# A change to a kernel

A Trainium2 kernel in raw Bass. Each change is traced through the code before it is run; then its result is given, and at the end why.

## The inputs

The reference program's inputs, by name, type and shape:

~~~text
x: float32 [128, 512]
src: int32 [2176]
dst: int32 [2176]
L0_gnn_W: float32 [8, 512, 64]
L0_gnn_a: float32 [8, 128, 1]
L0_ffn_r_w1: float32 [512, 128]
L0_ffn_r_b1: float32 [128]
L0_ffn_r_w2: float32 [128, 3]
L0_ffn_r_b2: float32 [3]
L0_ffn_wq0: float32 [512, 512]
L0_ffn_wk0: float32 [512, 512]
L0_ffn_wv0: float32 [512, 512]
L0_ffn_wo0: float32 [512, 512]
L0_ffn_wq1: float32 [512, 512]
L0_ffn_wk1: float32 [512, 256]
L0_ffn_wv1: float32 [512, 256]
L0_ffn_wo1: float32 [512, 512]
L0_ffn_wq2: float32 [512, 512]
L0_ffn_wk2: float32 [512, 64]
L0_ffn_wv2: float32 [512, 64]
L0_ffn_wo2: float32 [512, 512]
L1_gnn_norm1_g: float32 [512]
L1_gnn_norm1_b: float32 [512]
L1_gnn_norm2_g: float32 [512]
L1_gnn_norm2_b: float32 [512]
L1_gnn_W_conv: float32 [512, 512]
L1_gnn_b_conv: float32 [512]
L1_gnn_Wq: float32 [512, 512]
L1_gnn_Wk: float32 [512, 512]
L1_gnn_Wv: float32 [512, 512]
L1_gnn_Wo: float32 [512, 512]
L1_gnn_proj: float32 [256, 64]
L1_ffn_w_q: float32 [512, 512]
L1_ffn_keys: float32 [8, 256, 2, 32]
L1_ffn_weight_down_embed: float32 [2048, 512]
L1_ffn_weight_up_embed: float32 [2048, 512]
L2_gnn_virt_h: float32 [1, 512]
L2_gnn_virt_edge_index: int32 [2, 1]
L2_gnn_Wq: float32 [512, 512]
L2_gnn_Wk: float32 [512, 512]
L2_gnn_Wv: float32 [512, 512]
L2_gnn_bn_gamma: float32 [512]
L2_gnn_bn_beta: float32 [512]
L2_ffn_gate_Wk: float32 [512, 512]
L2_ffn_gate_bk: float32 [512]
L2_ffn_expert_queries: float32 [8, 512]
L2_ffn_Wqkv: float32 [8, 1536, 512]
L2_ffn_bqkv: float32 [8, 1536]
L2_ffn_Wo: float32 [8, 512, 512]
L2_ffn_bo: float32 [8, 512]
L2_ffn_g1: float32 [8, 512]
L2_ffn_be1: float32 [8, 512]
L2_ffn_W1: float32 [8, 64, 512]
L2_ffn_bf1: float32 [8, 64]
L2_ffn_W2: float32 [8, 512, 64]
L2_ffn_bf2: float32 [8, 512]
L2_ffn_g2: float32 [8, 512]
L2_ffn_be2: float32 [8, 512]
L3_gnn_W1: float32 [512, 512]
L3_gnn_b1: float32 [512]
L3_gnn_W2: float32 [512, 512]
L3_gnn_b2: float32 [512]
L3_gnn_W3: float32 [512, 512]
L3_gnn_b3: float32 [512]
L3_ffn_router_w: float32 [512, 8]
L3_ffn_router_b: float32 [8]
L3_ffn_Wi: float32 [8, 512, 2048]
L3_ffn_Wh: float32 [8, 512, 2048]
L3_ffn_b: float32 [8, 2048]
L3_ffn_Wo: float32 [8, 512, 512]
L3_ffn_bo: float32 [8, 512]
~~~

## The kernel

This version passes the check below. Parts that the changes do not touch are left out, as marked.

~~~python
from contextlib import ExitStack
import concourse.bass as bass
from concourse import mybir
F32 = mybir.dt.float32
BF16 = mybir.dt.bfloat16
I32 = mybir.dt.int32
U32 = mybir.dt.uint32
ALU = mybir.AluOpType
ACT = mybir.ActivationFunctionType
AX = mybir.AxisListType
P = 128
D = 512
CH = D // P
H = 8
DH = D // H
# ... lines 16 to 25 left out
E = 8
# ... lines 27 to 29 left out
BV, BO, G1, BE1, G2 = range(5)
N1G, N1B, N2G, N2B, BCONV, BNG, BNB, GATEB, GCNB1, GCNB2 = range(10)
DENSE_USED = {
    "l0_W": ("gqa_k_projected", 1),
    "perf_wq": ("perf_qk_projected", 1), "perf_wk": ("perf_qk_projected", 1), "perf_wv": ("perf_v_projected", 1),
# ... lines 35 to 41 stand in the diff
SLOTS = 6
STEPS = {
    "gat_tensor_steps": [("gat_h_projected", 1), ("edges_counted", 1), ("gat_s_transposed", 1),
                         ("gat_scored", 1), ("gat_prob_transposed", 2), ("gat_attended", 1)],
    "gat_vector_steps": [("one_hot_ready", 2), ("gat_s_ready", 2), ("gat_a_used", 1), ("gat_lr_ready", 2),
# ... lines 47 to 58 left out
    "gps_vector_steps": [("perf_rows_ready", 1), ("perf_t_scaled", 2), ("perf_t_ready", 1), ("perf_sq_ready", 1),
                         ("perf_kmax_ready", 1), ("perf_kmax_rows_ready", 1), ("perf_bias_ready1", 1),
                         ("perf_qmax_ready", 1), ("perf_bias_ready0", 1), ("perf_features_ready", 2),
                         ("perf_kv_ready", 2), ("perf_q_t_ready0", 1), ("perf_ctx_ready", 1), ("perf_ctx_t_ready0", 1)],
    "gps_scalar_steps": [("perf_v_ready", 1), ("perf_exp_ready", 2), ("conv_h_ready", 1), ("perf_kv_ready_act", 2),
# ... lines 64 to 73 stand in the diff
                            ("lstm_gated_t_ready", 1)],
}
STEP_BASE = {}
for _semaphore, _steps in STEPS.items():
# ... lines 78 to 81 left out
def build(nc, A, out):
    ctx = ExitStack()
    signals = {}
    def sig(name):
        name = STEP_BASE.get(name, (name, 0))[0]
        if name not in signals:
            signals[name] = ctx.enter_context(nc.semaphore(name))
        return signals[name]
    def at(name, value):
        return sig(name), STEP_BASE.get(name, (name, 0))[1] + value
    with ctx:
        def sb(name, shape, dt=F32):
            return ctx.enter_context(nc.sbuf_tensor(name, shape, dt))
        ps = ctx.enter_context(nc.psum_tensor("ps", [P, 8, 512], F32))
# ... lines 96 to 104 left out
        attn_a = erows[:, 0, 0:2, :]
        cols = sb("cols", [P, 10, CH])
        proj_t = sb("proj_t", [P, PERF_M])
        keys_t = sb("keys_t", [P, 2, KEYS])
# ... lines 109 to 114 stand in the diff
        router_b = sb("router_b", [P, E])
        lstm_b = sb("lstm_b", [P, E * 16])
        lstm_hb = sb("lstm_hb", [P, E * 16])
        lstm_bo = sb("lstm_bo", [E, D])
        ident = sb("ident", [P, P])
# ... lines 120 to 139 left out
        y_t = sb("y_t", [P, CH, P])
        z_t = sb("z_t", [P, CH, P])
# ... lines 142 to 147 left out
        ctxv = sb("ctxv", [P, D])
# ... lines 149 to 178 left out
        small = sb("small", [P, 32])
# ... lines 180 to 188 left out
        gate8 = sb("gate8", [P, E])
# ... lines 190 to 216 left out
        def matrix(name, n=D):
            return slot(name)[:, 0:CH * n].rearrange("p (c n) -> p c n", c=CH)
# ... lines 219 to 222 left out
        hd = ctxv[:, :].rearrange("p (g a d) -> p g a d", g=4, a=2)
# ... lines 224 to 235 left out
        def ctx_half(copy, a):
            r = slice(DH * a, DH * a + DH)
            pt = ps[r, a, 0:CH * PERF_N].rearrange("p (c n) -> p c n", c=CH)
            copy(x1_t[r, :, 0:PERF_N], pt)
            return copy(x1_t[r, :, PERF_N:P], pt[:, :, PERF_N - 1:PERF_N].broadcast_to([DH, CH, P - PERF_N]))
# ... lines 241 to 244 left out
        def _(sp):
# ... lines 246 to 262 left out
            def load_l2_rows(e, u):
                sp.dma_start(erows[:, u], A["l2_rows"][e].rearrange("(a r) n -> a r n", a=1)
                             .broadcast_to([P, 5, D])).then_inc(sig(f"l2_rows_landed{u}"), 16)
# ... lines 266 to 270 left out
            sp.dma_start(attn_a, A["gat_a"].rearrange("(a r) n -> a r n", a=1).broadcast_to([P, 2, D])) \
# ... lines 272 to 279 left out
            sp.dma_start(cols[:], A["cols"]).then_inc(sig("params_landed"), 16)
            sp.dma_start(proj_t[0:DH], A["proj_t"]).then_inc(sig("params_landed"), 16)
            sp.dma_start(proj_t[DH:P], A["proj_t"]).then_inc(sig("params_landed"), 16)
            for tile, name in ((keys_t[:], "keys_t"), (bqk[:], "bqk"), (bf1[:], "bf1"), (eq_t[:], "eq_t"),
# ... lines 284 to 286 left out
            sp.dma_start(gcn_b3[:], A["gcn_b3"].broadcast_to([P, D])).then_inc(sig("late_params_landed"), 16)
            sp.dma_start(router_b[:], A["router_b"].broadcast_to([P, E])).then_inc(sig("late_params_landed"), 16)
# ... lines 289 to 347 left out
        def _(pool):
            pool.memset(ident[:], 0.0).then_inc(sig("pool_cleared"), 1)
# ... lines 350 to 354 left out
            pool.affine_select(out=ident[:], in_=ident[:], compare_op=ALU.not_equal, fill=1.0, base=0,
# ... lines 356 to 378 left out
            def pair_sums(k):
                for h in (2 * k, 2 * k + 1):
# ... lines 381 to 384 left out
                    pool.tensor_tensor(peer_all[:, h % 4, :].rearrange("p (i j) -> p i j", i=TOPK),
                                       topv[:, h % 4, :].unsqueeze(2).broadcast_to([P, TOPK, TOPK]),
                                       topif[:, h % 4, :].unsqueeze(1).broadcast_to([P, TOPK, TOPK]), ALU.add) \
                        .then_inc(sig("peer_sum_ready"), 1)
            def diagonal(k):
# ... lines 390 to 392 left out
                pool.tensor_scalar(x1_t[:, 0, :], ident[:], pickinv[:, 2 * k:2 * k + 1], None, ALU.mult) \
# ... lines 394 to 427 left out
        def _(act):
            for tile, name in ((src_i[:], "src"), (dst_i[:], "dst")):
                act.dma_start(tile, A[name]).then_inc(sig("edges_landed"), 16)
            act.preload_act_table(ACT.Exp)
            def layer_norm_t(k):
                for half in range(2):
                    act.wait_ge(*at("y_transposed", 2 * k + half + 1))
                    last = nc.scalar.copy(y_t[:, 2 * half:2 * half + 2, :].rearrange("p c n -> p (c n)"),
                                          ps[:, 7 - half, 0:2 * P])
                last.then_inc(sig("y_t_ready"), 1)
            def exps(scores_max, done, n, scale, halves=range(2)):
                for a in halves:
                    act.wait_ge(*at(scores_max, n * 2 + (a + 1)))
                    for g in range(4):
                        s = 4 * a + g
                        last = nc.scalar.activation(prob[:, s, :], ps[:, 3 + a, g * P:(g + 1) * P], ACT.Exp,
                                                    bias=nmax_s[:, s:s + 1], scale=scale, accum_out=rsum[:, s:s + 1])
# ... lines 445 to 448 left out
            nc.scalar.copy(v[:, 0:D], bank(0)).then_inc(sig("gat_h_ready"), 1)
# ... lines 450 to 452 left out
            for h in range(H):
                if h % 4 == 0:
                    act.wait_ge(*at("gat_max_ready", h // 4 + 1))
                nc.scalar.activation(prob[:, h, :], prob[:, h, :], ACT.Exp, bias=nmax[:, h:h + 1],
                                     accum_out=rsum[:, h:h + 1]).then_inc(sig("gat_prob_ready"), 1)
            act.wait_ge(*at("gat_prob_transposed", 2))
            nc.scalar.copy(prob_t[:, 4:8, :].rearrange("p h n -> p (h n)"), bank(6)).then_inc(sig("gat_prob_t_ready1"), 1)
            act.wait_ge(*at("gat_out_ready", 1))
            nc.scalar.activation(t1[:], ctxv[:], ACT.Exp, bias=small[:, 0:1], accum_out=small[:, 1:2]) \
# ... lines 462 to 464 left out
            nc.scalar.activation(r_p[0:1, 0:3], r_p[0:1, 0:3], ACT.Exp, bias=small[0:1, 0:1], accum_out=small[0:1, 1:2]) \
# ... lines 466 to 469 left out
            for m in range(CH):
                nc.scalar.copy(gqa_wk[:, m].rearrange("p c n -> p (c n)"),
# ... lines 472 to 474 left out
            nc.scalar.copy(qk_t[:, 0:CH, :].rearrange("p c n -> p (c n)"), bank(0)).then_inc(sig("gqa_q_ready"), 1)
            exps("gqa_max_ready", "gqa_exps_ready", 0, DH ** -0.5)
            act.wait_ge(*at("gqa_prob_transposed", 2))
            nc.scalar.copy(prob_t[:, 4:8, :].rearrange("p h n -> p (h n)"), bank(7)).then_inc(sig("gqa_prob_t_ready1"), 1)
            act.wait_ge(*at("gqa_attended", 1))
            nc.scalar.copy(ctx_t[:].rearrange("p c n -> p (c n)"), bank(4)).then_inc(sig("gqa_ctx_t_ready"), 1)
# ... lines 481 to 483 left out
            for a in range(2):
                r = slice(DH * a, DH * a + DH)
                last = nc.scalar.copy(pair_v[r, :, a, 0:DH],
                                      ps[r, 1, :].rearrange("p (g a d) -> p g a d", g=4, a=2)[:, :, a, :])
            last.then_inc(sig("perf_v_ready"), 1)
            for w in (1, 0):
                act.wait_ge(*at(f"perf_bias_ready{w}", 1))
                for g in range(4):
                    last = nc.scalar.activation(wide[:, w, g * PERF_M:(g + 1) * PERF_M],
                                                ps[:, 4 + 2 * w + g // 2, (g % 2) * PERF_M:(g % 2 + 1) * PERF_M],
                                                ACT.Exp, bias=small[:, 16 + 4 * w + g:17 + 4 * w + g])
                last.then_inc(sig("perf_exp_ready"), 1)
            act.wait_ge(*at("conv_h_projected", 1))
            nc.scalar.copy(ctxv[:], bank(3)).then_inc(sig("conv_h_ready"), 1)
            act.wait_ge(*at("perf_kv_done", 1))
            for k in (1, 3):
                nc.scalar.copy(kv_sb[:, k, :], ps[:, KV_BANKS[k], 0:4 * (DH + 1)]).then_inc(sig("perf_kv_ready_act"), 1)
            act.wait_ge(*at("perf_q_transposed", 1))
            nc.scalar.copy(prob_t[:, 4:8, :].rearrange("p h n -> p (h n)"), bank(5)).then_inc(sig("perf_q_t_ready1"), 1)
            act.wait_ge(*at("conv_mixed", 1))
            for c in range(CH):
                last = nc.scalar.activation(ctx_t[:, c, :], ps[:, 3, c * P:(c + 1) * P], ACT.Relu,
                                            bias=cols[:, BCONV, c:c + 1])
            last.then_inc(sig("conv_t_ready"), 1)
            act.wait_ge(*at("perf_ctx_transposed", 1))
            ctx_half(nc.scalar.copy, 1).then_inc(sig("perf_ctx_t_ready1"), 1)
# ... lines 510 to 517 left out
            act.preload_act_table(ACT.Exp)
            def diagonal(k):
                act.wait_ge(*at("peer_inv_ready", k + 1))
                if k:
                    act.wait_ge(*at("peer_head_added", 2 * k))
                nc.scalar.mul(x1_t[:, 1, :], ident[:], pickinv[:, 2 * k + 1:2 * k + 2]).then_inc(sig("peer_diag_ready1"), 1)
            for k in range(H // 2):
                for h in (2 * k, 2 * k + 1):
# ... lines 526 to 531 stand in the diff
            layer_norm_t(4)
            act.wait_ge(*at("exph_q_projected", 1))
            nc.scalar.copy(qk_t[:, 0:CH, :].rearrange("p c n -> p (c n)"), bank(0)).then_inc(sig("exph_q_ready"), 1)
            for a in range(2):
                act.wait_ge(*at("exph_clipped", a + 1))
                nc.scalar.activation(prob[:, 4 * a:4 * a + 4, :], prob[:, 4 * a:4 * a + 4, :], ACT.Exp,
                                     scale=DH ** -0.5).then_inc(sig("exph_exp_ready"), 1)
            act.wait_ge(*at("exph_v_projected", 1))
            nc.scalar.copy(heads_v[:, :, 0:DH], bank_heads(2)).then_inc(sig("exph_v_ready"), 1)
            layer_norm_t(5)
            def q_bias(n):
                act.wait_ge(*at("l2_qk_projected", n * 2 + 1))
                for c in range(CH):
                    last = nc.scalar.activation(qk_t[:, c, :], ps[:, 0, c * P:(c + 1) * P], ACT.Identity,
                                                bias=bqk[:, bass.ds(n * 8 + c, 1)])
                last.then_inc(sig("l2_q_ready"), 1)
            def prob_t_copy(n):
                act.wait_ge(*at("l2_prob_transposed", n * 2 + 2))
                nc.scalar.copy(prob_t[:, 4:8, :].rearrange("p h n -> p (h n)"), bank(6)).then_inc(sig("l2_prob_t_ready1"), 1)
            def expert_act(n, b, has_next, has_second):
                act.wait_ge(*at("l2_attended", n + 1))
                nc.scalar.copy(ctx_t[:].rearrange("p c n -> p (c n)"), bank(b)).then_inc(sig("l2_ctx_t_ready"), 1)
# ... lines 554 to 559 left out
                nc.scalar.copy(x1_t[:].rearrange("p c n -> p (c n)"), bank(7)).then_inc(sig("l2_x1_t_ready"), 1)
                act.wait_ge(*at("l2_h1_projected", n + 1))
                nc.scalar.activation(h1_t[0:F2, :], ps[0:F2, 7, 0:P], ACT.Gelu, bias=bf1[:, bass.ds(n, 1)]) \
                    .then_inc(sig("l2_h1_ready"), 1)
                if has_next and not has_second:
                    prob_t_copy(n + 1)
                act.wait_ge(*at("l2_h2_projected", n + 1))
                nc.scalar.activation(h2[:], bank(7), ACT.Gelu).then_inc(sig("l2_h2_ready"), 1)
                if has_second:
# ... lines 569 to 582 stand in the diff
            with act.Fori(0, E // 2 - 1) as i:
                for u in range(2):
                    expert_act(i * 2 + u, 7, True, True)
            expert_act(E - 2, 7, True, False)
            expert_act(E - 1, 0, False, False)
            layer_norm_t(6)
            for k in range(3):
                act.wait_ge(*at("gcn_h_projected", 2 * k + 1))
                nc.scalar.copy(ctxv[:, 0:D // 2], ps[:, 0, 0:D // 2]).then_inc(sig("gcn_h_ready0"), 1)
                if k < 2:
                    act.wait_ge(*at("gcn_mixed", 2 * k + 1))
                    for c in range(2):
                        last = nc.scalar.activation(z_t[:, c, :], ps[:, 1, c * P:(c + 1) * P], ACT.Relu,
                                                    bias=cols[:, GCNB1 + k, c:c + 1])
# ... lines 597 to 599 left out
            nc.scalar.activation(gate8[:], gated[:], ACT.Exp, bias=small[:, 0:1]).then_inc(sig("router_exp_ready"), 1)
            def lstm_act(n):
                for j, (tile, bias, scale, first) in enumerate((
# ... lines 603 to 607 left out
                    for c in range(CH):
                        last = nc.scalar.activation(tile[:, c, :], ps[:, j, c * P:(c + 1) * P], ACT.Tanh,
                                                    bias=bias[:, bass.ds(n * 16 + (first + c), 1)], scale=scale)
                    last.then_inc(sig("l3_gate_ready"), 1)
                act.wait_ge(*at("l3_cell_ready", n + 1))
                nc.scalar.activation(prob_t[:, 4:8, :].rearrange("p c n -> p (c n)"), t1[:], ACT.Tanh, scale=0.5) \
# ... lines 614 to 617 left out
        def _(pe):
            def weights(name):
                pe.wait_ge(*at(f"dense_landed{DENSE.index(name) % SLOTS}", landed[name]))
            def keep_clock(b, times=8):
                for _ in range(times):
                    pe.matmul(ps[:, b, 3 * P:4 * P], ident[:], ident[:], start=True, stop=True)
            def layer_norm_transpose(k):
                for half in range(2):
                    pe.wait_ge(*at("y_ready", 2 * k + half + 1))
                    for c in range(2):
                        f = (2 * half + c) * P
                        last = pe.transpose(ps[:, 7 - half, c * P:(c + 1) * P], y[:, f:f + P], ident[:])
# ... lines 630 to 636 left out
            def project_t(b, in_t, w, chunks=CH, first=0, n=P):
                for m in range(chunks):
                    for c in range(CH):
                        last = pe.matmul(ps[:, b, m * n:(m + 1) * n], w[:, c, (first + m) * P:(first + m + 1) * P],
                                         in_t[:, c, 0:n], start=(c == 0), stop=(c == CH - 1))
                return last
# ... lines 643 to 650 left out
            def transpose_half(ready, done, n, a, b):
                pe.wait_ge(*at(ready, n * 2 + (a + 1)))
                for g in range(4):
                    last = pe.transpose(ps[:, b, g * P:(g + 1) * P], prob[:, 4 * a + g, :], ident[:])
# ... lines 655 to 664 left out
            def transpose_rows(b, rows):
                for c in range(CH):
                    last = pe.transpose(ps[:, b, c * P:(c + 1) * P], rows[:, c * P:(c + 1) * P], ident[:])
                return last
            pe.wait_ge(*at("const_ready", 3))
            keep_clock(6, times=14)
            layer_norm_transpose(0)
            pe.wait_ge(*at("y_t_ready", 1))
            weights("l0_W")
            last = project(0, y_t, matrix("l0_W"))
# ... lines 675 to 680 left out
            keep_clock(7, times=7)
            pe.wait_ge(*at("gat_s_ready", 2))
            pe.transpose(ps[0:40, 1, 0:P], s_cat[:], ident[:]).then_inc(sig("gat_s_transposed"), 1)
            keep_clock(7, times=6)
# ... lines 685 to 688 left out
            keep_clock(7, times=21)
            pe.wait_ge(*at("gat_prob_ready", 4))
            for h in range(H):
                if h >= 4:
                    pe.wait_ge(*at("gat_prob_ready", h + 1))
                last = pe.transpose(ps[:, 5 + h // 4, h % 4 * P:(h % 4 + 1) * P], prob[:, h, :], ident[:])
# ... lines 695 to 703 left out
            keep_clock(7, times=24)
# ... lines 705 to 709 left out
            keep_clock(1, times=1)
# ... lines 711 to 719 left out
            pe.transpose(ps[:, 5, 0:P], cnt_sd[:], ident[:]).then_inc(sig("counts_transposed"), 1)
            keep_clock(1, times=16)
            pe.wait_ge(*at("y_t_ready", 2))
            def project_copied(b, w, copied):
                for m in range(CH):
                    pe.wait_ge(*at(copied, m + 1))
                    for c in range(CH):
                        last = pe.matmul(ps[:, b, m * P:(m + 1) * P], w[:, m, c, :], y_t[:, c, :],
# ... lines 728 to 731 left out
            pe.transpose(ps[:, 6, 0:P], mean_ds[:], ident[:])
            pe.transpose(ps[:, 6, P:2 * P], gcn_ds[:], ident[:]).then_inc(sig("adjacency_transposed"), 1)
            project_copied(1, gqa_wk, "gqa_wk_copied").then_inc(sig("gqa_k_projected"), 1)
            pe.wait_ge(*at("gqa_wv_landed", 16))
            project_term(2, y_t, gqa_wv, 0)
# ... lines 737 to 739 left out
            for c in range(1, CH):
                last = project_term(2, y_t, gqa_wv, c)
            last.then_inc(sig("gqa_v_projected"), 1)
            keep_clock(0, times=2)
            for a in range(2):
                transpose_half("gqa_prob_ready", "gqa_prob_transposed", 0, a, 5 + 2 * a)
                keep_clock(0, times=2)
            pe.wait_ge(*at("gqa_v_ready", 1))
            attend(4, "gqa_prob_t_ready0", "gqa_prob_t_ready1", 0).then_inc(sig("gqa_attended"), 1)
            keep_clock(0, times=2)
# ... lines 750 to 752 left out
            keep_clock(7, times=12)
            layer_norm_transpose(2)
            pe.wait_ge(*at("y_t_ready", 3))
            weights("perf_wq")
            project_t(0, y_t, matrix("perf_wq"))
            weights("perf_wk")
            project_t(3, y_t, matrix("perf_wk")).then_inc(sig("perf_qk_projected"), 1)
            pe.wait_ge(*at("perf_rows_ready", 1))
            weights("perf_wv")
            project(1, x1_t, matrix("perf_wv")).then_inc(sig("perf_v_projected"), 1)
# ... lines 763 to 775 left out
            pe.transpose(ps[0:4, 2, P:2 * P], small[:, 4:8], ident[:]).then_inc(sig("perf_kmax_transposed"), 1)
            performer_products(0)
            pe.wait_ge(*at("perf_kmax_rows_ready", 1))
            pe.matmul(ps[:, 2, 2 * P:2 * P + 4], perf_r[:].rearrange("g a n -> g (a n)"), ident[0:4, 0:4],
                      start=True, stop=True).then_inc(sig("perf_kmax_spread"), 1)
            pe.wait_ge(*at("bn_out_ready", CH))
            weights("conv")
            project(3, z_t, matrix("conv")).then_inc(sig("conv_h_projected"), 1)
# ... lines 784 to 793 left out
            for g in range(4):
                for m in range(2):
                    s = 2 * g + m
                    last = pe.transpose(ps[:, 4 + s // 4, s % 4 * P:(s % 4 + 1) * P],
                                        wide[:, 0, g * PERF_M + m * P:g * PERF_M + (m + 1) * P], ident[:])
# ... lines 799 to 801 left out
            for c in range(CH):
                last = pe.matmul(ps[:, 3, c * P:(c + 1) * P], ctxv[:, c * P:(c + 1) * P], mean_sd[:],
# ... lines 804 to 815 left out
            keep_clock(2, times=6)
            pe.wait_ge(*at("perf_ctx_ready", 1))
            for a in range(2):
                r = slice(DH * a, DH * a + DH)
                for g in range(4):
                    last = pe.matmul(ps[r, a, g * PERF_N:(g + 1) * PERF_N], ctxv[r, g * DH:(g + 1) * DH], ident[r, r],
                                     start=True, stop=True)
            last.then_inc(sig("perf_ctx_transposed"), 1)
            keep_clock(2, times=2)
            pe.wait_ge(*at("perf_ctx_t_ready0", 1))
            pe.wait_ge(*at("perf_ctx_t_ready1", 1))
            weights("perf_wo")
            for half in range(2):
                project_t(3 + 2 * half, x1_t, matrix("perf_wo"), chunks=2, first=2 * half) \
                    .then_inc(sig("perf_o_projected"), 1)
            keep_clock(2, times=16)
            for c in range(CH):
                pe.wait_ge(*at("bn_out_ready", 1 * CH + c + 1))
                last = pe.transpose(ps[:, 2, c * P:(c + 1) * P], z_t[:, c, :], ident[:])
            last.then_inc(sig("gps_out_transposed"), 1)
            keep_clock(6, times=12)
            layer_norm_transpose(3)
            pe.wait_ge(*at("y_t_ready", 4))
            weights("peer_wq")
            project_t(0, y_t, matrix("peer_wq"), chunks=2).then_inc(sig("peer_q_projected"), 1)
            project_t(5, y_t, matrix("peer_wq"), chunks=2, first=2).then_inc(sig("peer_q_projected"), 1)
# ... lines 842 to 849 left out
            weights("peer_tables")
            pe.wait_ge(*at("peer_q_rest_ready", 1))
            for m in range(2):
                for c in range(CH):
                    last = pe.matmul(ps[:, 5, m * P:(m + 1) * P], peer_down[:, c, m * P:(m + 1) * P], qk_t[:, c, :],
# ... lines 855 to 862 stand in the diff
                    last = pe.matmul(ps[:, 6 + m, 0:P], peer_pick[:, h % 4, m * P:(m + 1) * P], x1_t[:, h % 2, :],
                                     start=(h == 0), stop=(h == H - 1))
                last.then_inc(sig("peer_head_added"), 1)
            pe.wait_ge(*at("peer_weights_ready", 1))
            for m in range(2):
                last = pe.matmul(bank(0), z_t[:, m, :], peer_up[:, m, :], start=(m == 0), stop=(m == 1))
            last.then_inc(sig("peer_up_projected"), 1)
            keep_clock(7, times=12)
            layer_norm_transpose(4)
            pe.wait_ge(*at("y_t_ready", 5))
            weights("exph_wq")
            project_t(0, y_t, matrix("exph_wq")).then_inc(sig("exph_q_projected"), 1)
            weights("exph_wk")
            project_t(1, y_t, matrix("exph_wk")).then_inc(sig("exph_k_projected"), 1)
            weights("exph_wv")
            project_term(2, y_t, matrix("exph_wv"), 0)
            pe.wait_ge(*at("exph_q_ready", 1))
# ... lines 880 to 886 left out
            for c in range(1, CH):
                last = project_term(2, y_t, matrix("exph_wv"), c)
            last.then_inc(sig("exph_v_projected"), 1)
            pe.wait_ge(*at("exph_v_ready", 1))
# ... lines 891 to 896 left out
            keep_clock(7, times=4)
            pe.wait_ge(*at("exph_h_ready", 1))
            transpose_rows(0, ctxv).then_inc(sig("exph_h_transposed"), 1)
            keep_clock(7, times=16)
            for c in range(CH):
                pe.wait_ge(*at("bn_out_ready", 2 * CH + c + 1))
                last = pe.transpose(ps[:, 1, c * P:(c + 1) * P], z_t[:, c, :], ident[:])
            last.then_inc(sig("exph_out_transposed"), 1)
            keep_clock(7, times=12)
            layer_norm_transpose(5)
            pe.wait_ge(*at("y_t_ready", 6))
            def expert_q(u, parts):
                for m in parts:
                    for c in range(CH):
                        last = pe.matmul(ps[:, 0, m * P:(m + 1) * P], l2_wqk(u)[:, c, m * P:(m + 1) * P],
                                         y_t[:, c, :], start=(c == 0), stop=(c == CH - 1))
                if m == CH - 1:
                    last.then_inc(sig("l2_qk_projected"), 1)
            def expert_k(u, parts):
                for m in parts:
                    for c in range(CH):
                        last = pe.matmul(ps[:, 1, m * P:(m + 1) * P], l2_wqk(u)[:, c, (CH + m) * P:(CH + m + 1) * P],
                                         y_t[:, c, :], start=(c == 0), stop=(c == CH - 1))
                if m == CH - 1:
                    last.then_inc(sig("l2_qk_projected"), 1)
            def expert_v(u, parts):
                for c in parts:
                    last = project_term(2, y_t, l2_wv(u), c)
                if c == CH - 1:
                    last.then_inc(sig("l2_v_projected"), 1)
            def expert_scores(n):
                pe.wait_ge(*at("l2_q_ready", n + 1))
# ... lines 929 to 947 left out
            def x1_transposes(n):
                for c in range(CH):
                    if c % 2 == 0:
                        pe.wait_ge(*at("l2_x1_ready", n * 2 + (c // 2 + 1)))
                    last = pe.transpose(ps[:, 7, c * P:(c + 1) * P], x1[:, c * P:(c + 1) * P], ident[:])
# ... lines 953 to 962 left out
            def expert_pe(n, u, it):
                expert_attend(n, 7)
                pe.wait_ge(*at(f"l2_wqk_landed{u}", it * 16 + 32))
                expert_q(u, (0,))
                expert_o(n, u, it)
                expert_q(u, (1, 2, 3))
# ... lines 969 to 974 left out
                probs_t(n + 1, (0, 1))
                pe.wait_ge(*at(f"l2_wv_landed{1 - u}", it * 16 + 16 * (u + 1)))
                expert_v(1 - u, range(CH))
                expert_scores(n + 2)
# ... lines 979 to 994 stand in the diff
            pe.wait_ge(*at("l2_wv_landed0", 16))
            expert_v(0, (0, 1))
            pe.wait_ge(*at("gated_ready", 1))
            pe.transpose(ps[0:E, 7, 0:P], gated[:], ident[:]).then_inc(sig("gated_transposed"), 1)
            expert_v(0, (2, 3))
            pe.wait_ge(*at("gated_t_ready", 1))
            pe.matmul(bank(7), gated_t[:], be2[:], start=True, stop=True).then_inc(sig("be2_shared"), 1)
# ... lines 1002 to 1016 left out
            keep_clock(1, times=2)
            expert_o(E - 1, 1, last_pair)
            keep_clock(1, times=14)
            pe.wait_ge(*at("l2_h2_ready", E))
            x1_transposes(E - 1)
            keep_clock(1, times=3)
            expert_h1(E - 1, 1, last_pair)
            keep_clock(1, times=2)
            expert_h2(E - 1, 1)
            keep_clock(1, times=26)
# ... lines 1027 to 1029 left out
            for k in range(3):
                weights(f"gcn_w{k + 1}")
                for half in range(2):
                    for c in range(CH):
                        if k and half == 0 and c % 2 == 0:
                            pe.wait_ge(*at(f"gcn_z_ready{c // 2}", k))
                        last = pe.matmul(ps[:, 2 * half, 0:D // 2], (z_t if k else y_t)[:, c, :],
                                         matrix(f"gcn_w{k + 1}")[:, c, half * D // 2:(half + 1) * D // 2],
                                         start=(c == 0), stop=(c == CH - 1))
                    last.then_inc(sig("gcn_h_projected"), 1)
                for half in range(2):
                    pe.wait_ge(*at(f"gcn_h_ready{half}", k + 1))
                    if k < 2:
                        for c in range(2):
                            last = pe.matmul(ps[:, 1 + 2 * half, c * P:(c + 1) * P],
                                             ctxv[:, (2 * half + c) * P:(2 * half + c + 1) * P], gcn_sd[:],
                                             start=True, stop=True)
                    else:
                        last = pe.matmul(ps[:, 1 + 2 * half, 0:D // 2], gcn_sd[:], ctxv[:, half * D // 2:(half + 1) * D // 2],
                                         start=True, stop=True)
                    last.then_inc(sig("gcn_mixed"), 1)
            keep_clock(7, times=12)
            layer_norm_transpose(7)
            pe.wait_ge(*at("y_t_ready", 8))
            def lstm_gates(n, u, it, gates=range(3)):
                for j in gates:
# ... lines 1056 to 1061 left out
                    project_t(j, y_t, w, first=first).then_inc(sig("l3_gates_projected"), 1)
# ... lines 1063 to 1069 left out
            for c in range(CH):
                last = pe.matmul(ps[:, 6, 0:E], y_t[:, c, :], router_w[:, c, :], start=(c == 0), stop=(c == CH - 1))
# ... lines 1072 to 1074 left out
            pe.transpose(ps[0:E, 5, 0:P], gated[:], ident[:]).then_inc(sig("lstm_gated_transposed"), 1)
# ... lines 1076 to 1086 left out
        def _(dve):
# ... lines 1088 to 1103 left out
            def batch_norm(k, in_t, gamma, beta):
# ... lines 1105 to 1109 left out
                dve.tensor_tensor(bn_shift[:], bn_mv[:, :, 0], cols[:, gamma, :], ALU.mult)
                settle()
                dve.wait_ge(*at("bn_rstd_ready", k + 1))
                dve.tensor_tensor(bn_scale[:], bn_rstd[:], cols[:, gamma, :], ALU.mult)
                dve.tensor_tensor(bn_shift[:], bn_rstd[:], bn_shift[:], ALU.mult)
                settle()
                dve.tensor_tensor(bn_shift[:], cols[:, beta, :], bn_shift[:], ALU.subtract)
                settle()
                for c in range(CH):
                    dve.tensor_scalar(z_t[:, c, :], in_t[:, c, :], bn_scale[:, c:c + 1], bn_shift[:, c:c + 1],
                                      ALU.mult, ALU.add).then_inc(sig("bn_out_ready"), 1)
            def maxima(scored, done, n, scale):
                for a in range(2):
                    s = slice(4 * a, 4 * a + 4)
                    dve.wait_ge(*at(scored, n * 2 + (a + 1)))
                    dve.tensor_reduce(nmax[:, s], bank_chunks(3 + a), AX.X, ALU.max, negate=True)
                    settle()
                    dve.tensor_scalar(nmax_s[:, s], nmax[:, s], scale, None, ALU.mult).then_inc(sig(done), 1)
            def normalise(exps_done, done, n, halves=range(2)):
                for a in halves:
# ... lines 1130 to 1133 left out
                    dve.tensor_tensor(prob[:, s, :], prob[:, s, :], rinv[:, s].unsqueeze(2).broadcast_to([P, 4, P]),
# ... lines 1135 to 1148 left out
            for k, ends in enumerate((src_f, dst_f)):
                dve.tensor_tensor(one_hot[:, k, :, :],
                                  iota_f[:].unsqueeze(1).broadcast_to([P, EDGES_PER_PARTITION, P]),
                                  ends[:].unsqueeze(2).broadcast_to([P, EDGES_PER_PARTITION, P]),
# ... lines 1153 to 1158 left out
            for k in range(2):
                dve.tensor_reduce(s_cat[:, 32 * k:32 * k + H], wide[:, k, 0:D].rearrange("p (h d) -> p h d", h=H),
                                  AX.X, ALU.add).then_inc(sig("gat_s_ready"), 1)
# ... lines 1162 to 1166 left out
            dve.tensor_tensor(gat_r[32:32 + H], gat_r[32:32 + H],
                              ps[32:32 + H, 1, 0:P].unsqueeze(1).broadcast_to([H, H, P]), ALU.mult) \
# ... lines 1169 to 1172 left out
            dve.tensor_tensor(gat_cap[:], ps[:, 5, 0:P], ident[:], ALU.add)
# ... lines 1174 to 1178 left out
            for a in range(2):
# ... lines 1180 to 1185 left out
                dve.tensor_reduce(nmax[:, s], prob[:, s, :], AX.X, ALU.max, negate=True).then_inc(sig("gat_max_ready"), 1)
# ... lines 1187 to 1195 left out
            dve.tensor_reduce(small[:, 0:1], ctxv[:], AX.X, ALU.max, negate=True).then_inc(sig("gat_out_ready"), 1)
# ... lines 1197 to 1261 left out
            dve.tensor_copy(x1_t[:].rearrange("p c (a n) -> p c a n", a=2),
                            y_t[:, :, 0:PERF_N].unsqueeze(2).broadcast_to([P, CH, 2, PERF_N])).then_inc(sig("perf_rows_ready"), 1)
# ... lines 1264 to 1277 left out
            def row_maxima(out, w):
                dve.tensor_reduce(out, ps[:, 4 + 2 * w:6 + 2 * w, :].rearrange("p b (g m) -> p (b g) m", m=PERF_M),
                                  AX.X, ALU.max).then_inc(sig("perf_kmax_ready" if w else "perf_qmax_ready"), 1)
# ... lines 1281 to 1307 left out
            dve.tensor_tensor(ctx_t[:], ctx_t[:], y_t[:], ALU.add)
# ... lines 1309 to 1318 left out
            for a, r in enumerate(halves):
                last = dve.tensor_tensor(
                    ctxv[r, 0:4 * DH].rearrange("p (b g d) -> p b g d", b=2, g=2), num[a][:, :, :, 0:DH],
                    small[r, 24:28].rearrange("p (b g) -> p b g", b=2).unsqueeze(3).broadcast_to([DH, 2, 2, DH]), ALU.mult)
# ... lines 1323 to 1337 left out
            def search(k):
# ... lines 1339 to 1375 left out
                for b, work, h in picks:
                    dve.wait_ge(*at("peer_exp_ready", h + 1))
# ... lines 1378 to 1389 left out
            for m in range(2):
                last = dve.tensor_tensor(z_t[:, m, :], ps[:, 6 + m, 0:P], x1_t[:, 2 + m, :], ALU.mult)
# ... lines 1392 to 1403 left out
            for a in range(2):
                s = slice(4 * a, 4 * a + 4)
                dve.wait_ge(*at("exph_exp_ready", a + 1))
                dve.tensor_tensor(prob_t[:, s, :], prob[:, s, :], cnt_sd[:].unsqueeze(1).broadcast_to([P, 4, P]), ALU.mult) \
# ... lines 1408 to 1415 left out
            for a in range(2):
                last = dve.tensor_tensor(hd[:, :, a, :], num[:, a, :, 0:DH], zz[:, a, :].unsqueeze(2).broadcast_to([P, 4, DH]),
# ... lines 1418 to 1420 left out
            dve.tensor_tensor(ctx_t[:], y_t[:], bank_chunks(0), ALU.add)
# ... lines 1422 to 1426 left out
            def top2():
                dve.max(gtop[:], gate8[:])
                settle()
                dve.max_index(gidx[:], gtop[:], gate8[:])
# ... lines 1431 to 1455 left out
            def expert_dve(n, u, next_it, has_next, has_second):
# ... lines 1457 to 1488 left out
                settle()
                dve.scalar_tensor_tensor(acc[:] if has_next else x[:], t1[:], rg[:], acc[:], ALU.mult, ALU.add) \
                    .then_inc(sig("l2_expert_added" if has_next else "x_updated"), 1)
                if has_second:
# ... lines 1493 to 1500 stand in the diff
            dve.wait_ge(*at("gate_exp_ready", 1))
            dve.reciprocal(small[:, 2:3], small[:, 1:2])
            settle()
            dve.tensor_scalar(gate8[:], gate8[:], small[:, 2:3], None, ALU.mult)
# ... lines 1505 to 1518 left out
            dve.wait_ge(*at("gated_transposed", 1))
            dve.tensor_copy(gated_t[:], ps[0:E, 7, 0:P]).then_inc(sig("gated_t_ready"), 1)
            v_bias(0, 0, 0)
            dve.wait_ge(*at("be2_shared", 1))
# ... lines 1523 to 1532 left out
            for k in range(3):
                dve.wait_ge(*at("gcn_h_projected", 2 * k + 2))
                dve.tensor_copy(ctxv[:, D // 2:], ps[:, 2, 0:D // 2]).then_inc(sig("gcn_h_ready1"), 1)
                if k < 2:
                    dve.wait_ge(*at("gcn_mixed", 2 * k + 2))
                    for c in range(2):
                        last = dve.tensor_scalar(z_t[:, 2 + c, :], ps[:, 3, c * P:(c + 1) * P],
                                                 cols[:, GCNB1 + k, 2 + c:3 + c], 0.0, ALU.add, ALU.max)
# ... lines 1541 to 1549 left out
            dve.tensor_tensor(gate8[:], ps[:, 6, 0:E], router_b[:], ALU.add)
# ... lines 1551 to 1555 left out
            dve.tensor_tensor(small[:, 4:5], gate8[:, 0:1], gate8[:, 1:2], ALU.add)
            dve.tensor_scalar(gated[:], iota_f[:, 0:E], gidxf[:, 0:1], gate8[:, 0:1], ALU.is_equal, ALU.mult)
            dve.tensor_scalar(small[:, 8:16], iota_f[:, 0:E], gidxf[:, 1:2], gate8[:, 1:2], ALU.is_equal, ALU.mult)
# ... lines 1559 to 1564 left out
            dve.tensor_scalar(gate8[:], gated[:], 0.5, None, ALU.mult)
# ... lines 1566 to 1575 left out
            def lstm_add(n, u):
                settle()
                dve.wait_ge(*at("l3_o_projected", n + 1))
                dve.scalar_tensor_tensor(acc[:], bank(3 + u), gate8[:, bass.ds(n, 1)], acc[:], ALU.mult, ALU.add) \
# ... lines 1580 to 1596 left out
            dve.scalar_tensor_tensor(acc[:], bank(4), gate8[:, E - 1:E], acc[:], ALU.mult, ALU.add) \
                .then_inc(sig("x_updated"), 1)
def lay_out(inputs):
    import numpy as np
    a = {k: np.asarray(v) for k, v in inputs.items()}
    def by_partition(w):
        s = w.shape
        w = w.reshape(*s[:-2], s[-2] // P, P, s[-1])
        return np.moveaxis(w, -3, -2)
    def columns(w):
        return np.moveaxis(w.reshape(*w.shape[:-1], -1, P), -1, 0)
    swap = lambda w: np.swapaxes(w, -1, -2)
    o = {"x": a["x"], "src": a["src"].reshape(P, -1), "dst": a["dst"].reshape(P, -1)}
    o["l0_W"] = by_partition(a["L0_gnn_W"].transpose(1, 0, 2).reshape(D, D))
    o["gat_a"] = a["L0_gnn_a"].reshape(H, 2, DH).transpose(1, 0, 2).reshape(2, D)
    for k in ("wq", "wk", "wv", "wo"):
        stack = np.stack([np.repeat(w.reshape(D, -1, DH), D // w.shape[1], axis=1).reshape(D, D)
                          for w in (a[f"L0_ffn_{k}{n}"] for n in range(3))])
        w = by_partition(stack)
# ... lines 1616 to 1618 left out
    o["r_w1"] = by_partition(a["L0_ffn_r_w1"])
# ... lines 1620 to 1622 left out
    o["conv"] = by_partition(a["L1_gnn_W_conv"])
    for k in ("q", "k", "v", "o"):
        o[f"perf_w{k}"] = by_partition(a[f"L1_gnn_W{k}"])
    o["proj_t"] = swap(a["L1_gnn_proj"])
    o["peer_wq"] = by_partition(a["L1_ffn_w_q"])
    o["keys_t"] = a["L1_ffn_keys"].reshape(2, 4, KEYS, 2, 32).transpose(3, 1, 4, 0, 2).reshape(2, P, 2, KEYS)
    o["peer_down"] = by_partition(swap(a["L1_ffn_weight_down_embed"]))
# ... lines 1630 to 1636 stand in the diff
    o["l2_wo"] = by_partition(swap(a["L2_ffn_Wo"]))
    o["l2_w1"] = by_partition(swap(a["L2_ffn_W1"]))
    o["l2_w2"] = np.concatenate([swap(a["L2_ffn_W2"]), a["L2_ffn_bf2"][:, None, :]], axis=1)
    o["l2_rows"] = np.stack([a["L2_ffn_bqkv"][:, 2 * D:], a["L2_ffn_bo"], a["L2_ffn_g1"], a["L2_ffn_be1"],
                             a["L2_ffn_g2"]], axis=1)
    o["bqk"] = columns(a["L2_ffn_bqkv"][:, 0:2 * D]).reshape(P, -1)
    o["bf1"] = swap(a["L2_ffn_bf1"])
    o["be2"] = a["L2_ffn_be2"]
    for n in range(3):
        o[f"gcn_w{n + 1}"] = by_partition(a[f"L3_gnn_W{n + 1}"])
    o["gcn_b3"] = a["L3_gnn_b3"].reshape(1, D)
    o["router_w"] = by_partition(a["L3_ffn_router_w"])
    o["router_b"] = a["L3_ffn_router_b"].reshape(1, E)
    o["l3_wi"] = by_partition(a["L3_ffn_Wi"])
    o["l3_wo"] = by_partition(a["L3_ffn_Wo"])
    o["lstm_b"] = columns(a["L3_ffn_b"]).reshape(P, -1)
    o["lstm_bo"] = a["L3_ffn_bo"]
    o["cols"] = columns(np.stack([a[k] for k in (
# ... lines 1655 to 1669 left out
~~~

## The check

Each version is built for the chip and then run in the instruction-level simulator with its race detector on. The run must end, and the outputs must be finite and agree with the reference within bounds. A version can fail by a data race, a semaphore race, a deadlock, NaN or inf, wrong values, a read of memory that it has not written, or a refusal by the build. The simulator fills memory that was never written with NaN and refuses most reads of bytes that still belong to an earlier tile.

## Change 1, to the kernel above

~~~diff
--- before.py
+++ after.py
@@ -35,7 +35,7 @@
     "conv": ("conv_h_projected", 1), "perf_wo": ("perf_o_projected", 2),
     "peer_wq": ("peer_q_projected", 2), "peer_tables": ("peer_up_projected", 1),
     "exph_wq": ("exph_q_projected", 1), "exph_wk": ("exph_k_projected", 1), "exph_wv": ("exph_v_projected", 1),
-    "gate_wk": ("gate_keys_projected", 1),
+    "gate_wk": ("gate_folded", 1),
     "gcn_w1": ("gcn_h_projected", 2), "gcn_w2": ("gcn_h_projected", 4), "gcn_w3": ("gcn_h_projected", 6),
 }
 DENSE = list(DENSE_USED)
@@ -64,10 +64,10 @@
                          ("perf_q_t_ready1", 1), ("conv_t_ready", 1), ("perf_ctx_t_ready1", 1)],
     "exph_tensor_steps": [("exph_q_projected", 1), ("exph_k_projected", 1), ("exph_scored", 2), ("exph_v_projected", 1),
                           ("exph_attended", 1), ("exph_h_transposed", 1), ("exph_out_transposed", 1),
-                          ("gate_keys_projected", 1), ("gate_scored", 1), ("gated_transposed", 1), ("be2_shared", 1)],
+                          ("gate_scored", 1), ("gated_transposed", 1), ("be2_shared", 1)],
     "exph_vector_steps": [("exph_k_ready", 1), ("exph_clipped", 2), ("exph_weights_ready", 2), ("exph_h_ready", 1),
                           ("gate_max_ready", 1), ("gated_ready", 1), ("gated_t_ready", 1)],
-    "exph_scalar_steps": [("exph_q_ready", 1), ("exph_exp_ready", 2), ("exph_v_ready", 1), ("gate_keys_ready", 1),
+    "exph_scalar_steps": [("exph_q_ready", 1), ("exph_exp_ready", 2), ("exph_v_ready", 1),
                           ("gate_exp_ready", 1), ("router_exp_ready", 1)],
     "router_tensor_steps": [("router_scored", 1), ("lstm_gated_transposed", 1), ("lstm_bo_shared", 1)],
     "router_vector_steps": [("lstm_hb_ready", 1), ("router_max_ready", 1), ("lstm_gated_ready", 1),
@@ -109,6 +109,7 @@
         bqk = sb("bqk", [P, E * 8])
         bf1 = sb("bf1", [F2, E])
         eq_t = sb("eq_t", [P, CH, E])
+        gate_m = sb("gate_m", [P, CH + 1, E])
         be2 = sb("be2", [E, D])
         gcn_b3 = sb("gcn_b3", [P, D])
         router_w = sb("router_w", [P, CH, E])
@@ -526,6 +527,13 @@
                     act.wait_ge(*at("peer_best_ready", h + 1))
                     nc.scalar.activation(peer_exp[:, h % 4, :], peer_all[:, h % 4, :], ACT.Exp,
                                          bias=negbest[:, h % 4:h % 4 + 1]).then_inc(sig("peer_exp_ready"), 1)
+                if k == 1:
+                    act.wait_ge(*at("gate_folded", 1))
+                    nc.scalar.copy(ctxv[0:E, :], ps[0:E, 0, :]).then_inc(sig("gate_fold_ready"), 1)
+                if k == 2:
+                    act.wait_ge(*at("gate_fold_transposed", 1))
+                    nc.scalar.copy(gate_m[:].rearrange("p c e -> p (c e)"), ps[:, 0, 0:(CH + 1) * E]) \
+                        .then_inc(sig("gate_m_ready"), 1)
                 if k:
                     diagonal(k - 1)
             diagonal(H // 2 - 1)
@@ -569,14 +577,9 @@
                     prob_t_copy(n + 1)
                     act.preload_act_table(ACT.Exp)
             q_bias(0)
-            act.wait_ge(*at("gate_keys_projected", 1))
-            for c in range(CH):
-                last = nc.scalar.activation(z_t[:, c, :], ps[:, 2, c * P:(c + 1) * P], ACT.Identity,
-                                            bias=cols[:, GATEB, c:c + 1])
-            last.then_inc(sig("gate_keys_ready"), 1)
             exps("l2_max_ready", "l2_exps_ready", 0, DH ** -0.5)
             act.wait_ge(*at("gate_max_ready", 1))
-            nc.scalar.activation(gate8[:], ps[:, 5, 0:E], ACT.Exp, bias=small[:, 0:1], scale=D ** -0.5,
+            nc.scalar.activation(gate8[:], gate8[:], ACT.Exp, bias=small[:, 0:1], scale=D ** -0.5,
                                  accum_out=small[:, 1:2]).then_inc(sig("gate_exp_ready"), 1)
             q_bias(1)
             prob_t_copy(0)
@@ -855,8 +858,22 @@
                                      start=(c == 0), stop=(c == CH - 1))
             last.then_inc(sig("peer_down_projected"), 1)
             for h in range(H):
+                if h == 2:
+                    weights("gate_wk")
+                    for c in range(CH):
+                        last = pe.matmul(ps[0:E, 0, :], eq_t[:, c, :], matrix("gate_wk")[:, c, :],
+                                         start=(c == 0), stop=(c == CH - 1))
+                    last.then_inc(sig("gate_folded"), 1)
+                if h == 4:
+                    pe.wait_ge(*at("gate_fold_ready", 1))
+                    for c in range(CH):
+                        pe.transpose(ps[:, 0, c * E:(c + 1) * E], ctxv[0:E, c * P:(c + 1) * P], ident[0:E, 0:E])
+                    for c in range(CH):
+                        last = pe.matmul(ps[:, 0, CH * E:(CH + 1) * E], cols[:, GATEB, c:c + 1].broadcast_to([P, P]),
+                                         eq_t[:, c, :], start=(c == 0), stop=(c == CH - 1))
+                    last.then_inc(sig("gate_fold_transposed"), 1)
                 if h in (2, 4, 6):
-                    keep_clock(5, times=14 if h == 2 else 3)
+                    keep_clock(5, times=2 if h < 6 else 3)
                 pe.wait_ge(*at("peer_masked", h + 1))
                 pe.wait_ge(*at(f"peer_diag_ready{h % 2}", h // 2 + 1))
                 for m in range(2):
@@ -979,16 +996,14 @@
             pe.wait_ge(*at("l2_wqk_landed0", 16))
             expert_q(0, range(CH))
             expert_k(0, range(CH))
-            weights("gate_wk")
-            project_t(2, y_t, matrix("gate_wk")).then_inc(sig("gate_keys_projected"), 1)
+            pe.wait_ge(*at("gate_m_ready", 1))
+            for c in range(CH):
+                last = pe.matmul(ps[:, 5, 0:E], y_t[:, c, :], gate_m[:, c, :], start=(c == 0), stop=(c == CH - 1))
+            last.then_inc(sig("gate_scored"), 1)
+            pe.wait_ge(*at("l2_wqk_landed1", 16))
+            expert_q(1, (0,))
             expert_scores(0)
-            pe.wait_ge(*at("l2_wqk_landed1", 16))
-            expert_q(1, (0, 1))
-            pe.wait_ge(*at("gate_keys_ready", 1))
-            for c in range(CH):
-                last = pe.matmul(ps[:, 5, 0:E], z_t[:, c, :], eq_t[:, c, :], start=(c == 0), stop=(c == CH - 1))
-            last.then_inc(sig("gate_scored"), 1)
-            expert_q(1, (2, 3))
+            expert_q(1, (1, 2, 3))
             expert_k(1, range(CH))
             pe.wait_ge(*at("gate_exp_ready", 1))
             probs_t(0, (0, 1))
@@ -1493,8 +1508,11 @@
                     v_bias(n + 1, 1 - u, next_it)
             k_bias(0)
             maxima("l2_scored", "l2_max_ready", 0, DH ** -0.5)
+            dve.wait_ge(*at("gate_m_ready", 1))
             dve.wait_ge(*at("gate_scored", 1))
-            dve.tensor_reduce(small[:, 2:3], ps[:, 5, 0:E], AX.X, ALU.max, negate=True)
+            dve.tensor_tensor(gate8[:], ps[:, 5, 0:E], gate_m[:, CH, :], ALU.add)
+            settle()
+            dve.tensor_reduce(small[:, 2:3], gate8[:], AX.X, ALU.max, negate=True)
             settle()
             dve.tensor_scalar(small[:, 0:1], small[:, 2:3], D ** -0.5, None, ALU.mult).then_inc(sig("gate_max_ready"), 1)
             normalise("l2_exps_ready", "l2_prob_ready", 0)
@@ -1630,7 +1648,7 @@
     o["peer_up"] = a["L1_ffn_weight_up_embed"]
     for k in ("q", "k", "v"):
         o[f"exph_w{k}"] = by_partition(a[f"L2_gnn_W{k}"])
-    o["gate_wk"] = by_partition(swap(a["L2_ffn_gate_Wk"]))
+    o["gate_wk"] = by_partition(a["L2_ffn_gate_Wk"])
     o["eq_t"] = by_partition(swap(a["L2_ffn_expert_queries"]))
     qkv = by_partition(swap(a["L2_ffn_Wqkv"]))
     o["l2_wqk"], o["l2_wv"] = qkv[..., 0:2 * D], qkv[..., 2 * D:]
~~~

### Trace

1. Hunks in order.
- `DENSE_USED["gate_wk"]` now names `gate_folded`.
- The step lists drop `gate_keys_projected` and `gate_keys_ready`.
- New SBUF tile `gate_m` [128, 5, 8] fp32.
- ACT peer loop: at k==1 it waits on `gate_folded` and copies bank 0 to `ctxv[0:8]`. At k==2 it waits on `gate_fold_transposed` and copies bank 0 to `gate_m`.
- ACT L2 start: the key-bias block is gone, and Exp now reads `gate8`.
- PE peer loop: at h==2 it folds into bank 0, at h==4 it does transposes and a bias matmul in bank 0. `keep_clock` counts change.
- PE L2 start: the gate score goes to bank 5 directly, and `expert_q(1, (0,))` moves ahead of `expert_scores(0)`.
- DVE: adds the bias row into `gate8` and reduces from it.
- `lay_out`: `gate_wk` is no longer swapped.

2. Step lists. `at` adds the base from the list, so removing an entry shifts the later bases for waiters alike. The printed PE order is still `exph_out_transposed`, `gate_scored`, `gated_transposed`, `be2_shared`. On ACT it is `exph_v_ready`, then `gate_exp_ready`, then `router_exp_ready`. Both match their lists. `gate_folded`, `gate_fold_ready`, `gate_fold_transposed` and `gate_m_ready` are in no printed list and get one semaphore each. The total of semaphores cannot be formed from the printed lines.

3. Space. `gate_m` takes 5·8·4 = 160 bytes per partition, which is small growth.

4. Algebra. `eq_t[p,c,e]` is EQ[e, 128c+p]. With the swap removed, `gate_wk[p,c,n]` is Wk[128c+p, n]. The fold gives sum over d of EQ[e,d]·Wk[d,n] as [8, 512]. The old score was sum over d of EQ[e,d]·(Wk y + b)[d], which equals y·(EQ Wk)^T + EQ·b. The transposes put 128×8 blocks at columns 0:32. The matmul with the broadcast `cols` puts EQ·b at columns 32:40 on all 128 partitions, and `gate_m` is 40 wide. Its `start` clears bits over bank 0 but not the transposed data, so the 40 columns read back intact. The values agree.

5. Operands. The fold has K=128, M=8, N=512, one full bank. The transposes take [8, 128] with `ident[0:E, 0:E]`. DVE's new add has one PSUM input and one SBUF input. All are legal as printed.

6. Weight landing. Counting `DENSE_USED`: `l0_W` 0, `perf_wq` 1, `perf_wk` 2, `perf_wv` 3, `conv` 4, `perf_wo` 5, then `peer_wq` 6 up to `gate_wk` 11. Slot 11 % 6 = 5 was held by `perf_wo`, released by `perf_o_projected` 2, before the peer part. The load code is left out, but this eviction does not depend on the peer loop. `eq_t` is loaded in the same loop as `keys_t`; the semaphore on that line and PE's wait for it are not printed.

7. Does the ACT wait at k==1 get its increment? The ACT order is:
- k=0: Exp for h=0 and h=1, with no diagonal since k is 0.
- k=1: Exp for h=2 and h=3, then `act.wait_ge(*at("gate_folded", 1))`, then the copy to `ctxv`, and only then `if k: diagonal(k - 1)`, which is `diagonal(0)`.

`diagonal(0)` writes `x1_t[:, 1, :]` and makes the first increment of `peer_diag_ready1`.

8. The PE order in `for h in range(H)`:
- h=0: waits `peer_masked` 1 and `peer_diag_ready0` 1, then the matmuls.
- h=1: waits `peer_masked` 2, then `at("peer_diag_ready1", 1 // 2 + 1)`, i.e. value 1.
- h=2: at the top, the fold and `.then_inc(sig("gate_folded"), 1)`.

So `gate_folded` is behind the h=1 wait on PE's stream, and that wait needs `diagonal(0)`, which is behind the `gate_folded` wait on ACT's stream.

9. Can anything else raise `peer_diag_ready1` to 1? The Pool `diagonal(k)` writes `x1_t[:, 0, :]` from `pickinv[:, 2k]`; its increment line is cut. PE's h=1 matmul reads `x1_t[:, h % 2, :]`, slot 1, which only the printed ACT `nc.scalar.mul` writes from `pickinv[:, 2k+1]` and marks `peer_diag_ready1`. A step base, if one exists, would be added to the waited value and would still require that ACT increment. `gate_folded` has one printed increment, on PE. The queues cannot step round their own waits, so the cycle PE h=1 → ACT `diagonal(0)` → `gate_folded` → PE h=2 is closed, independent of timing.

10. The same shape recurs at k==2. `gate_fold_transposed` is issued at h==4, after PE's h=3 wait for `peer_diag_ready1` 2, whose increment is `diagonal(1)`, placed after ACT's wait at k==2. This would be a second cycle.

11. Bank 0 before L2. `expert_q(0, ...)` fills bank 0, and ACT's `q_bias(0)` reads it and raises `l2_q_ready`. Formerly `expert_scores(0)`, beginning with `pe.wait_ge(*at("l2_q_ready", n + 1))`, came before any `expert_q(1, ...)`. Now `expert_q(1, (0,))` writes `ps[:, 0, 0:P]` after waits on only `gate_m_ready` and `l2_wqk_landed1`. Neither is visibly tied to ACT's read. This is a likely write-after-read race and bank conflict, since the Trainium skill's PSUM page says a TensorE write and a ScalarE read of one bank and quadrant at once is a collision. It lies well after the peer loop.

12. Bank 5 and `gate8`. DVE reads bank 5 before `gate_max_ready`. ACT then raises `gate_exp_ready`, for which PE waits before `probs_t(0, (0, 1))`. DVE's write of `gate8` is followed by `settle()` and the increments that ACT awaits, so this closes.

13. Ranking. The cycle of steps 7 to 9 is certain on every schedule and stands in the peer loop. The bank 0 race of step 11 would come later and is never reached. The forecast is that PE stops at h=1 and ACT at k=1, and the run does not end.

Verdict before the run: it deadlocks (chance of passing: 2 in 100).

### Result

The version deadlocked.

~~~text
DeadlockException: Deadlock detected!
simulate(): machine quiescent with 42 timeline(s) still parked — deadlock:
  core 0 I-130: parked on SemWait { wait: SyncWait { sync_type: semaphore, id: 132, ant_name: Some("peer_up_projected"), wait_mode: sem_ge_imm, wait_value: Some(1), wait_reg: None }, receive_overhead_ns: 0 }
  core 0 I-1425: parked on SemWait { wait: SyncWait { sync_type: semaphore, id: 191, ant_name: Some("peer_diag_ready1"), wait_mode: sem_ge_imm, wait_value: Some(1), wait_reg: None }, receive_overhead_ns: 29 }
  core 0 I-2855: parked on SemWait { wait: SyncWait { sync_type: semaphore, id: 188, ant_name: Some("peer_exp_ready"), wait_mode: sem_ge_imm, wait_value: Some(5), wait_reg: None }, receive_overhead_ns: 11 }
  core 0 I-328: parked on SemWait { wait: SyncWait { sync_type: semaphore, id: 160, ant_name: Some("peer_inv_ready"), wait_mode: sem_ge_imm, wait_value: Some(3), wait_reg: None }, receive_overhead_ns: 8 }
[cut]
~~~

## Trying a fix

Steps 7 to 9 found this fault: I-1425, waiting for `peer_diag_ready1` at 1, is PE at h=1. Pool's likely wait, I-328 (`peer_inv_ready` 3), is downstream. Moving the diagonal before both gate waits also cures step 10; step 11's race gets a `l2_q_ready` wait.

~~~diff
--- before.py
+++ after.py
@@ -528,4 +528,6 @@
                     nc.scalar.activation(peer_exp[:, h % 4, :], peer_all[:, h % 4, :], ACT.Exp,
                                          bias=negbest[:, h % 4:h % 4 + 1]).then_inc(sig("peer_exp_ready"), 1)
+                if k:
+                    diagonal(k - 1)
                 if k == 1:
                     act.wait_ge(*at("gate_folded", 1))
@@ -535,6 +537,4 @@
                     nc.scalar.copy(gate_m[:].rearrange("p c e -> p (c e)"), ps[:, 0, 0:(CH + 1) * E]) \
                         .then_inc(sig("gate_m_ready"), 1)
-                if k:
-                    diagonal(k - 1)
             diagonal(H // 2 - 1)
             layer_norm_t(4)
@@ -1002,4 +1002,5 @@
             last.then_inc(sig("gate_scored"), 1)
             pe.wait_ge(*at("l2_wqk_landed1", 16))
+            pe.wait_ge(*at("l2_q_ready", 1))
             expert_q(1, (0,))
             expert_scores(0)
~~~

`diagonal(0)` and `diagonal(1)` now precede the gate waits, so PE passes h=1 and h=3 and can raise both gate semaphores. The `gate_m` copy still precedes `diagonal(2)`, which PE needs at h=5, so bank 0 is free before the up projection. The added PE wait needs only `expert_q(0)` and closes no cycle. Left-out lines remain the risk: the landing of `eq_t`, the load order of `gate_wk`, and other users of `ctxv` or bank 0. Chance of passing: 76 in 100.

The patched version passed the check.

The pass confirms that the cycle is gone and that the moved copies leave order enough; the patched version was not run on a chip. It is a cure that keeps the fold and its places. The `l2_q_ready` hunk was not tested alone, so its need is unproven by a run. It puts the write of bank 0 by `expert_q(1, (0,))` after ACT's reads of that bank in `q_bias(0)`. Placing that call behind `expert_scores(0)` would also do. "Needs only `expert_q(0)`" is too short: ACT's `q_bias(0)` raises the signal, and that call in turn waits for `expert_q(0)`, which PE issues before the added wait.

## Why change 1 failed

The rule comes from the code: a queue does not pass its own wait, so a signal placed behind a wait cannot help to satisfy it. Before the change, ACT's peer loop had no wait between the Exps and `diagonal(k - 1)` except those inside `diagonal`, and PE's loop owed ACT nothing but `peer_head_added` of earlier heads. A chip would hang too: the Trainium skill's page on hangs names an unsatisfiable set of semaphore waits as a cause (not run).

The trace in hindsight. The forecast was right, and steps 7 to 9 decided it. The slot count (11 % 6 = 5), the 160 bytes and the columns 32:40 recount correctly.

The first result settles the first cycle only. The second, of step 10, holds by the code but was never reached, and the patched version lacks it. The bank 0 race of step 11 was not run either: the patched version adds `pe.wait_ge(*at("l2_q_ready", 1))` before `expert_q(1, (0,))`, so its pass neither shows nor refutes the suspicion. Steps 6 and 12 rested partly on left-out lines: the weight load code, the `eq_t` wait and `probs_t`. The pass bears them out for the patched version.

To carry over. When a wait is added to a queue, list the signals that the queue issues only later, and check that the awaited producer does not stand behind a wait for one of them, directly or through other queues. In a loop, check this trip by trip.
